# A change to a kernel

A Trainium2 kernel in raw Bass. Each change is traced through the code before it is run; then its result is given, and at the end why.

## The inputs

From the reference program:

~~~python
kernel_name = 'mk_xattn_ffn_d1_seqx_r4_8b3185'
~~~

The reference program's inputs, by name, type and shape:

~~~text
x: float32 [4, 512, 512]
ctx_512: float32 [4, 512, 128]
L0_xattn_q_norm_w: float32 [512]
L0_xattn_k_norm_w: float32 [128]
L0_xattn_w_out: float32 [512, 512]
L0_ffn_w_router: float32 [512, 128]
L0_ffn_w_gate: float32 [512, 2048]
L0_ffn_w_up: float32 [512, 2048]
L0_ffn_w_down: float32 [256, 512]
L0_ffn_amplitudes: float32 [128, 8, 2]
L0_ffn_expert_scale: float32 [128]
L0_ffn_shared_w_gate: float32 [512, 512]
L0_ffn_shared_w_up: float32 [512, 512]
L0_ffn_shared_w_down: float32 [512, 512]
~~~

## The kernel

This version passes the check below. Parts that the changes do not touch are left out, as marked.

~~~python
import math
from contextlib import ExitStack
import concourse.bass as bass
from concourse import mybir
class Plan:
    def __init__(self):
        self.steps = {"pe": [], "act": [], "dve": [], "pool": [], "sp": []}
        self.reached = {}
        self.sems = {}
        self.waited = {}
    def add(self, lane, name, issue):
        assert name not in self.reached, name
        self.steps[lane].append((issue, True))
        self.reached[name] = (self.sems[lane], sum(marks for _, marks in self.steps[lane]))
    def load(self, name, stream, count, issue):
        assert name not in self.reached, name
        sem, total = self.sems[stream]
        total += 16 * count
        self.sems[stream] = (sem, total)
        self.steps["sp"].append((lambda e, s=sem: issue(e, s), False))
        self.reached[name] = (sem, total)
    def need(self, engine, *names):
        for name in names:
            sem, count = self.reached[name]
            key = (id(engine), id(sem))
            if self.waited.get(key, 0) < count:
                engine.wait_ge(sem, count)
                self.waited[key] = count
    def run(self, lane, engine):
        for issue, marks in self.steps[lane]:
            last = issue(engine)
            if marks:
                last.then_inc(self.sems[lane], 1)
def attention_and_mixture_kernel(nc, x, ctx_in, q_norm_w, k_norm_w, w_out, w_router, w_gate, w_up,
# ... lines 35 to 39 left out
    P = 128
    B, T, C = x.shape
    KVW = ctx_in.shape[2]
    D = rope_cos.shape[1]
    HALF = D // 2
    KV = KVW // D
    G = C // D // KV
    TT = T // P
    NT = B * TT
    KC = C // P
    NC = B * KV
    NH = NC * G
    NE = w_router.shape[1]
    I = w_down.shape[0]
# ... lines 54 to 64 left out
    VS = PARTS + 2
# ... lines 66 to 68 left out
    LEAD = 6
    BASE = [sum(T - P * j for j in range(k)) for k in range(TT)]
    PW = sum(T - P * k for k in range(TT))
    XW = BASE[2]
    YW = PW - XW
    plan = Plan()
    need, add = plan.need, plan.add
    common = ExitStack()
    with common:
        def sb_in(stack):
            return lambda name, shape, dt=F32: stack.enter_context(nc.sbuf_tensor(name, shape, dt))
        sb = sb_in(common)
        x1 = sb("x1", [P, NT, C])
        raw = sb("raw", [P, KC, 2 * I])
# ... lines 83 to 92 left out
        sb = sb_in(att_mem)
        cos_t = sb("cos_t", [P, TT, D])
        sin_t = sb("sin_t", [P, TT, D])
        ident16 = sb("ident16", [P, P], BF16)
        mask_kq = sb("mask_kq", [P, P], BF16)
        mask_qk = sb("mask_qk", [P, T])
# ... lines 99 to 105 stand in the diff
        ssk = sb("ssk", [P, 2, TT])
        sc = sb("sc", [P, 2, 8, TT])
# ... lines 108 to 114 stand in the diff
        k_st = sb("k_st", [ROWS, KR, T], F32R)
        vp = sb("vp", [P, 2, TT, KV, VS], BF16)
        vr = sb("vr", [P, TT, KVW])
        mx = sb("mx", [P, 2, TT, G])
        mhl = sb("mhl", [P, 2, TT, 2 * G], F32R)
        m_t = sb("m_t", [2 * G, T], F32R)
        p32 = sb("p32", [P, 2, PW])
        p_h = sb("p_h", [P, 2, PW], F16)
        p_l = sb("p_l", [P, 2, PW], F16)
        osb = sb("osb", [P, 2, G, TT, VS])
        rinv = sb("rinv", [P, 2, G, TT])
        att = sb("att", [P, TT, P])
        o_h = sb("o_h", [P, KV, T], F32R)
        o_l = sb("o_l", [P, KV, T], F32R)
        wo_h = sb("wo_h", [P, KC, C], F32R)
        wo_l = sb("wo_l", [P, KC, C], F32R)
        att_mem.close()
        ffn_mem = ExitStack()
        sb = sb_in(ffn_mem)
        t_h = sb("t_h", [P, KC, NT * P], F32R)
        t_l = sb("t_l", [P, KC, NT * P], F32R)
        macc = sb("macc", [P, NT, I])
        w_h = sb("w_h", [P, 2, KC, 2 * I], F32R)
        w_l = sb("w_l", [P, 2, KC, 2 * I], F32R)
# ... lines 139 to 142 left out
        wt = sb("wt", [P, NT, NK])
# ... lines 144 to 148 left out
        wd_h = sb("wd_h", [P, I // P, C], F32R)
        wd_l = sb("wd_l", [P, I // P, C], F32R)
        first_mem = ExitStack()
        sb = sb_in(first_mem)
        rt_w = sb("rt_w", [P, KC, 2 * NE], F32R)
        xn = sb("xn", [P, 2, C])
# ... lines 155 to 164 left out
        sb = sb_in(last_mem)
        ws_h = sb("ws_h", [P, NS * I // P, C], F32R)
        ws_l = sb("ws_l", [P, NS * I // P, C], F32R)
# ... lines 168 to 177 left out
        y_bank = [bank[4], bank[5]]
        def sem(name):
            return common.enter_context(nc.semaphore(name))
# ... lines 181 to 190 stand in the diff
                e.memset(mask_qk[:], 0.0)
                e.memset(ident[:], 0.0)
                e.memset(ident16[:], 0.0)
# ... lines 194 to 196 left out
            def shapes(e):
                need(e, "zeroed")
                for m in (ident, ident16):
                    e.affine_select(out=m[:], in_=m[:], compare_op=ALU.not_equal, fill=1.0, base=0,
                                    pattern=[[-1, P]], channel_multiplier=1)
                e.affine_select(out=mask_kq[:], in_=mask_kq[:], compare_op=ALU.is_ge, fill=NEG,
                                base=0, pattern=[[1, P]], channel_multiplier=-1)
                tri = mask_qk[:, T - P:T]
                return e.affine_select(out=tri, in_=tri, compare_op=ALU.is_ge, fill=NEG,
# ... lines 206 to 218 left out
            def after_ones(e):
                need(e, "ones")
                return e.memset(half_neg, -0.5)
# ... lines 222 to 247 stand in the diff
            e.dma_start(cos_t[:], rope_cos.rearrange("(t p) d -> p t d", p=P)).then_inc(s, 16)
# ... lines 249 to 255 stand in the diff
                    need(e, ("ctx", b))
                    if b >= 2:
                        need(e, ("k_eps", b - 2))
                    if b >= 1:
# ... lines 260 to 266 stand in the diff
                if b >= 2:
                    need(e, ("k_tables", b - 2))
                return e.tensor_scalar(k_eps, ssk[:, r, :], EPS, None, ALU.add)
            add("pool", ("k_eps", b), eps)
            def power(e):
                need(e, ("k_eps", b))
# ... lines 273 to 298 stand in the diff
                need(e, ("agg", b, TT - 1), "consts")
                if b >= 2:
                    need(e, ("q_tables", b - 2))
# ... lines 302 to 307 left out
            def sq1(e):
                need(e, ("pow_b", b))
                return e.tensor_tensor(v1, var, r_ln, ALU.mult)
            add("pool", ("sq1", b), sq1)
            def sq2(e):
                need(e, ("sq1", b))
                return e.tensor_tensor(v2, v1, r_ln, ALU.mult)
            add("pool", ("sq2", b), sq2)
            def eps2(e):
                need(e, ("sq2", b))
                return e.tensor_scalar(v1, v2, EPS, None, ALU.add)
            add("pool", ("eps2", b), eps2)
            def pow_q(e):
                need(e, ("eps2", b))
                return e.tensor_tensor(s_rms, v1, half_neg[:, 0:TT], ALU.pow)
# ... lines 323 to 327 left out
            scaled_tables(b, "q", 0, s_q, ("scale_q", b), ("rope", b - 2, KV))
# ... lines 329 to 335 left out
                                           scale.unsqueeze(2).broadcast_to([P, TT, D]), ALU.mult)
                return last
            add("pool", (name + "_tables", b), tables)
# ... lines 339 to 352 stand in the diff
                else:
                    need(e, ("center", b, TT - 1), "tables_in")
                if prev >= 0:
                    need(e, ("rope", pb, pi))
                return e.tensor_tensor(rw_b[:, q], src, wb, ALU.mult)
            add("pool", ("rope_w", b, i), weigh)
            def cosine(e):
                need(e, ("rope_w", b, i), ("k_tables" if i == 0 else "q_tables", b))
                if prev >= 0:
# ... lines 362 to 390 stand in the diff
                if before:
                    need(e, before)
                for t in range(TT):
                    last = e.transpose(dst[:, t * P:(t + 1) * P], r1_b[:, q, t, :], ident[:])
                return last
            add("pe", ("turn", b, i), turn)
            def split_h(e):
                need(e, ("turn", b, i))
# ... lines 399 to 401 left out
            add("act", ("turned_h", b, i), split_h)
            def split_l(e):
                need(e, ("turned_h", b, i))
# ... lines 405 to 411 stand in the diff
                    def stack_k(e, s, j=j, c=c):
                        need(e, ("turned_l", b, i))
                        if c >= KR:
                            need(e, ("pass_b", (c - KR) * G + G - 1))
                        for row, part in ((0, turned_h), (D, turned_l), (2 * D, turned_h)):
                            e.dma_start(f32(k_st[row:row + D, c % KR, :]),
                                        f32(part[j * D:(j + 1) * D, q, :])).then_inc(s, 16)
                    plan.load(("k_st", c), f"k{c % KR}", 3, stack_k)
            else:
                c = b * KV + i - 1
                def stack_q(e, s):
                    need(e, ("turned_l", b, i))
                    if c >= QR:
                        need(e, ("pass_b", (c - QR) * G + G - 1))
                    for j in range(G):
                        for row, part in ((0, turned_h), (D, turned_h), (2 * D, turned_l)):
                            e.dma_start(f32(q_st[row:row + D, c % QR, j, :]),
                                        f32(part[j * D:(j + 1) * D, q, :])).then_inc(s, 16)
                plan.load(("q_st", c), f"q{c % QR}", 3 * G, stack_q)
            stacked = [("k_st", b * KV + j) for j in range(KV)] if i == 0 else [("q_st", b * KV + i - 1)]
            aliases[("stacked", n)] = stacked
        def values(b):
            r = b % 2
            part = lambda k: vp[:, r, :, :, k * D:(k + 1) * D]
            heads = lambda ap: ap.rearrange("p t (h d) -> p t h d", d=D)
            def v1(e):
                need(e, ("ctx", b))
# ... lines 439 to 457 stand in the diff
            def scores(e):
                need(e, ("k_st", c), ("q_st", c))
                if i >= 2:
                    need(e, ("max", (i - 2) // TT, (i - 2) % TT))
                w = max((t + 1) * P, 2 * P)
                return e.matmul(a_bank[i % 2][:, 0:w], q_st[0:MAXROW, c % QR, j, t * P:(t + 1) * P],
                                k_st[0:MAXROW, c % KR, 0:w], start=True, stop=True)
            add("pe", ("pass_a", n, t), scores)
        def row_max(n, t):
            c, j = n // G, n % G
            s, width = a_bank[(n * TT + t) % 2], (t + 1) * P
            def largest(e):
                need(e, ("pass_a", n, t), "masks")
                if c >= 2 and j == 0 and t == 0:
                    need(e, ("m_lo", c - 2))
# ... lines 473 to 492 stand in the diff
                    need(e, before)
                for t in range(TT):
                    last = e.transpose(dst[0:2 * G, t * P:(t + 1) * P], f32(mhl[:, r, t, :]), ident[:])
                return last
            add("pe", ("m_turn", c), m_turn)
            def m_out(e):
                need(e, ("m_turn", c))
                if c >= 1:
                    need(e, ("m_rows", c - 1))
                return e.activation(m_t[:], dst[0:2 * G, :], ACT.Copy)
            add("act", ("m_t", c), m_out)
            def rows(e, s):
                need(e, ("m_t", c))
                if c >= QR:
                    need(e, ("pass_b", (c - QR) * G + G - 1))
                for k in range(2):
                    e.dma_start(f32(q_st[MAXROW + k:MAXROW + k + 1, c % QR, :, :]),
                                f32(m_t[k * G:(k + 1) * G, :])).then_inc(s, 16)
            plan.load(("m_rows", c), f"m{r}", 2, rows)
        def pass_b(n):
            c, j, r = n // G, n % G, n % 2
            def tile_scores(e, k, out_ap, q0, mask_at):
                e.matmul(out_ap, k_st[:, c % KR, k * P:(k + 1) * P], q_st[:, c % QR, j, q0:T],
                         start=True, stop=True)
                return e.matmul(mask_at, ident16[:], mask_kq[:], start=False, stop=True,
                                skip_group_check=True)
            def scores_x(e):
                need(e, ("m_rows", c), "masks", "ones")
                if n >= 1:
                    need(e, ("exp_x16", n - 1))
                for k in range(2):
                    last = tile_scores(e, k, pair[:, BASE[k]:BASE[k] + T - k * P], k * P,
                                       pair[:, BASE[k]:BASE[k] + P])
                return last
            add("pe", ("pass_bx", n), scores_x)
            def scores_y(e):
                if n >= 1:
                    need(e, ("exp_y16", n - 1))
                tile_scores(e, 3, b_bank[:, P:3 * P], 2 * P, b_bank[:, 2 * P:3 * P])
                return tile_scores(e, 2, b_bank[:, 0:2 * P], 2 * P, b_bank[:, 0:P])
            add("pe", ("pass_b", n), scores_y)
            for name, src, at, width in (("x", pair, 0, XW), ("y", b_bank, XW, YW)):
                def exp32(e, name=name, src=src, at=at, width=width):
                    need(e, ("pass_bx" if name == "x" else "pass_b", n), "zeroed")
                    if n >= 2:
                        need(e, (f"p_l{name}", n - 2))
                    return e.activation(p32[:, r, at:at + width], src[:, 0:width], ACT.Exp,
                                        bias=log256, scale=SCALE)
                add("act", (f"exp_{name}32", n), exp32)
                def exp16(e, name=name, src=src, at=at, width=width):
                    if n >= 2:
                        need(e, ("pv", n - 2))
                    return e.activation(p_h[:, r, at:at + width], src[:, 0:width], ACT.Exp,
                                        bias=log256, scale=SCALE)
                add("act", (f"exp_{name}16", n), exp16)
        def low_part(n, name):
            r = n % 2
            cols = slice(0, XW) if name == "x" else slice(XW, PW)
            def low(e):
                need(e, (f"exp_{name}16", n))
# ... lines 553 to 564 stand in the diff
                    for k in range(t + 1):
                        for m, p in enumerate((p_h, p_l)):
                            at = BASE[k] + (t - k) * P
                            last = e.matmul(v_bank[:, t * VS:t * VS + VS - 1], p[:, r, at:at + P],
                                            vp[:, b % 2, k, kv, 0:VS - 1],
                                            start=(k == 0 and m == 0), stop=(k == t and m == 1))
                return last
            add("pe", ("pv", n), pv)
            def evacuate(e):
                need(e, ("pv", n))
                if c >= 2 and j == 0:
                    need(e, ("norm", c - 2))
                src = v_bank[:, 0:TT * VS].rearrange("p (t v) -> p t v", v=VS)[:, :, 0:VS - 1]
                return e.activation(osb[:, c % 2, j, :, 0:VS - 1], src, ACT.Copy)
            add("act", ("osb", n), evacuate)
        def combine(c):
            r, kv = c % 2, c % KV
            b = c // KV
            part = lambda k: osb[:, r, :, :, k * D:(k + 1) * D]
            dst = att[:].rearrange("p t (h d) -> p h t d", d=D)
            def inverse(e):
                need(e, ("osb", c * G + G - 1))
                if c >= 2:
                    need(e, ("norm", c - 2))
                return e.reciprocal(rinv[:, r], osb[:, r, :, :, PARTS])
            add("dve", ("rinv", c), inverse)
            def add12(e):
                need(e, ("osb", c * G + G - 1))
                return e.tensor_tensor(part(0), part(0), part(1), ALU.add)
            add("pool", ("add12", c), add12)
            def add3(e):
                need(e, ("add12", c))
                return e.tensor_tensor(part(0), part(0), part(2), ALU.add)
            add("pool", ("add3", c), add3)
            def norm(e):
# ... lines 600 to 602 left out
                return e.tensor_tensor(dst, part(0), rinv[:, r].unsqueeze(3).broadcast_to([P, G, TT, D]),
                                       ALU.mult)
            add("pool", ("norm", c), norm)
        def turn_out(c):
            r, kv, b = c % 2, c % KV, c // KV
            dst_m, before = take_m_bank(("o_l", c))
            def turn(e):
                need(e, ("norm", c), before)
# ... lines 611 to 613 left out
            add("pe", ("o_turn", c), turn)
            def split_h(e):
                need(e, ("o_turn", c))
                if b >= 1:
                    need(e, ("proj", b * TT - 1))
                return e.activation(o_h[:, kv, :], dst_m[:], ACT.Copy)
            add("act", ("o_h", c), split_h)
            def split_l(e):
                need(e, ("o_h", c))
# ... lines 623 to 631 stand in the diff
                for k in range(KC):
                    rows = slice(t * P, (t + 1) * P)
                    for m, (o, w) in enumerate(((o_h, wo_h), (o_h, wo_l), (o_l, wo_h))):
                        last = e.matmul(dst[:], o[:, k, rows], w[:, k, :], start=(k == 0 and m == 0),
                                        stop=(k == KC - 1 and m == 2))
# ... lines 637 to 651 stand in the diff
                    if before:
                        need(e, before)
                    for t in range(KC):
                        last = e.transpose(dst[:, t * P:(t + 1) * P], raw[:, t, k * P:(k + 1) * P],
                                           ident[:])
                    return last
                add("pe", ("wo_turn", k), turn)
                def split_h(e, k=k, dst=dst):
                    need(e, ("wo_turn", k))
                    return e.activation(wo_h[:, k, :], dst[:], ACT.Copy)
                add("act", ("wo_h", k), split_h)
# ... lines 663 to 674 stand in the diff
            add("dve", "amp_sq", square)
            def power(e):
                need(e, "amp_sq")
                return e.tensor_tensor(amp_s[:], amp[:, :, 0], amp[:, :, 1], ALU.add)
            add("dve", "amp_s", power)
            def total(e):
                need(e, "amp_s")
                return e.tensor_reduce(es[:, 1:2], amp_s[:], AX.X, ALU.add)
            add("dve", "amp_sum", total)
            def eps(e):
                need(e, "amp_sum")
                return e.tensor_scalar(es[:, 2:3], es[:, 1:2], EPS_FFN, None, ALU.add)
            add("dve", "amp_eps", eps)
            def inverse(e):
                need(e, "amp_eps")
                return e.reciprocal(es[:, 3:4], es[:, 2:3])
            add("dve", "amp_inv", inverse)
            def scaled(e):
# ... lines 693 to 699 stand in the diff
            for h in range(0, slots, 2):
                n = len(raw_uses)
                side = n % 2
                src = raw[:, 2 * side:2 * side + min(2, slots - h), :]
                def load(e, s, h=h, n=n, src=src):
                    need(e, ("wo_turn", KC - 1))
                    if n >= 2:
                        need(e, raw_uses[n - 2])
                    for dst, part in source(h, src):
                        e.dma_start(dst, part).then_inc(s, 16)
                plan.load((name, "raw", h), f"raw{side}", len(source(h, src)), load)
                for k in range(h, min(h + 2, slots)):
                    def split_h(e, k=k, h=h, src=src):
                        need(e, (name, "raw", h), *ready)
                        return e.activation(dst_h(k), src[:, k - h, :], ACT.Copy)
                    add("act", (name, "h", k), split_h)
                    def split_l(e, k=k, h=h, src=src):
                        need(e, (name, "h", k), *ready)
                        return e.tensor_tensor(dst_l(k), src[:, k - h, :], f32(dst_h(k)), ALU.subtract)
                    add("dve", (name, "l", k), split_l)
                raw_uses.append((name, "l", min(h + 1, slots - 1)))
        def chunk_weights(w):
# ... lines 722 to 725 left out
            ready = [("unit", w - 2, NT - 1)] if w >= 2 else attention_over
            split_weights(("w", w), source, lambda k: w_h[:, w % 2, k, :], lambda k: w_l[:, w % 2, k, :],
                          KC, ready)
        def router_weights():
            n = len(raw_uses)
            side = n % 2
            src = raw[:, 2 * side, :].rearrange("p (k n) -> p k n", n=NE)
            def load(e, s):
                if n >= 2:
                    need(e, raw_uses[n - 2])
                need(e, ("wo_turn", KC - 1))
                e.dma_start(src, w_router.rearrange("(k p) n -> p k n", p=P)).then_inc(s, 16)
            plan.load("rt_raw", f"raw{side}", 1, load)
            def split_h(e):
                need(e, "rt_raw", *attention_over)
                return e.activation(rt_w[:, :, 0:NE], src, ACT.Copy)
            add("act", "rt_h", split_h)
            def split_l(e):
                need(e, "rt_h")
                return e.tensor_tensor(rt_w[:, :, NE:2 * NE], src, f32(rt_w[:, :, 0:NE]), ALU.subtract)
            add("dve", "rt_l", split_l)
            raw_uses.append("rt_l")
        def down_weights():
            def source_of(m):
                return lambda h, dst: [(dst, m[h * P:(h + 2) * P, :].rearrange("(k p) n -> p k n", p=P))]
            split_weights("wd", source_of(w_down), lambda k: wd_h[:, k, :], lambda k: wd_l[:, k, :],
                          I // P, attention_over)
            split_weights("ws", source_of(shared_w_down), lambda k: ws_h[:, k, :],
                          lambda k: ws_l[:, k, :], NS * I // P, [("wt", NT - 1), ("cf_t", NT - 1)])
        f_items, y_items, g_items = [], [], []
        def take(items, banks, reader):
            items.append(reader)
            n = len(items) - 1
            return banks[n % len(banks)], (items[n - len(banks)] if n >= len(banks) else None)
        def normalize(g):
            r = g % 2
            def bn(e):
                need(e, ("x1", g), *attention_over)
                return e.bn_stats(st2[:, r, :], x1[:, g, :])
            add("dve", ("bn2", g), bn)
            def agg(e):
# ... lines 767 to 781 left out
            def norm(e):
# ... lines 783 to 788 left out
        def turn_x(g):
            r = g % 2
            dst, before = take(f_items, f_bank, ("t_l", g))
            view = dst[:].rearrange("p (k n) -> p k n", n=P)
            cols = slice(g * P, (g + 1) * P)
            def turn(e):
# ... lines 795 to 805 left out
            def split_l(e):
# ... lines 807 to 809 left out
        def route(g):
            r = g % 2
            dst, before = take(y_items, y_bank, ("logits", g))
# ... lines 813 to 896 left out
        def mix_weights(g):
            r = g % 2
            dst, before = take(f_items, f_bank, ("cf_t", g))
            def turn(e):
# ... lines 901 to 922 left out
        def unit(w, g):
            n = len(g_items)
            r = n % 2
            dst, before = take(g_items, g_bank, ("gb", w, g))
# ... lines 927 to 946 left out
            def first(e):
# ... lines 948 to 976 left out
        def turn_down(g):
            r = g % 2
            blocks = [("m", k) for k in range(I // P)] + [("s", k) for k in range(NS * I // P)]
            for half in range(2):
                part = blocks[half * 3:half * 3 + 3]
                dst, before = take(f_items, f_bank, ("d_l", g, half))
                def turn(e, part=part, dst=dst, before=before):
                    need(e, ("gb", NW - 1, g), ("gb", NW - 2, g), ("acc", NK - 1, g))
                    if before:
                        need(e, before)
                    for i, (kind, k) in enumerate(part):
                        src = macc[:, g, k * P:(k + 1) * P] if kind == "m" else hs[:, r, k * P:(k + 1) * P]
                        last = e.transpose(dst[:, i * P:(i + 1) * P], src, ident[:])
                    return last
                name = ("d_turn", g) if half else ("d_turn0", g)
                add("pe", name, turn)
# ... lines 993 to 1000 left out
                def split_l(e, half=half, view=view, rows=rows):
# ... lines 1002 to 1005 left out
                add("dve", ("d_l", g, half), split_l)
        def down(g):
            r = g % 2
            dst, before = take(y_items, y_bank, ("done", g))
            weights = ([(wd_h[:, k, :], wd_l[:, k, :]) for k in range(I // P)]
                       + [(ws_h[:, k, :], ws_l[:, k, :]) for k in range(NS * I // P)])
            def mm(e):
                need(e, ("d_l", g, 1), ("d_l", g, 0), ("wd", "l", I // P - 1),
                     ("ws", "l", NS * I // P - 1), before)
# ... lines 1015 to 1020 left out
            def finish(e):
                need(e, ("down", g))
                return e.tensor_tensor(x1[:, g, :], x1[:, g, :], dst[:], ALU.add)
            add("dve", ("done", g), finish)
            def store(e, s):
                need(e, ("done", g))
                b, t = g // TT, g % TT
                e.dma_start(out[b, t * P:(t + 1) * P, :], x1[:, g, :]).then_inc(s, 16)
            plan.load(("stored", g), f"out{g % 2}", 1, store)
        aliases = {}
        plain_need = plan.need
        def need_with_aliases(engine, *names):
            for name in names:
# ... lines 1034 to 1102 stand in the diff
            if 0 <= tick + 4 < NT:
                normalize(tick + 4)
            if 0 <= tick + 3 < NT:
                turn_x(tick + 3)
            if 0 <= tick < NT:
                mix_weights(tick)
            if 0 <= tick + 2 < NT:
                route(tick + 2)
            if 0 <= tick < NT:
# ... lines 1112 to 1114 left out
        for w in range(1, NK):
            for g in range(NT):
# ... lines 1117 to 1122 left out
        for g in range(NT + 1):
            if g < NT:
# ... lines 1125 to 1131 left out
        def finish_all(e, s):
            need(e, ("stored", NT - 1), ("stored", NT - 2))
        plan.load("end", "out0", 0, finish_all)
        with nc.Block() as block:
            @block.sync
            def _(e):
                plan.run("sp", e)
            @block.gpsimd
            def _(e):
                plan.run("pool", e)
            @block.scalar
            def _(e):
                plan.run("act", e)
            @block.vector
            def _(e):
                plan.run("dve", e)
            @block.tensor
            def _(e):
                plan.run("pe", e)
# ... lines 1151 to 1161 left out
def kernel(**inputs):
# ... lines 1163 to 1169 left out
    for name, a in given + [("rope_cos", cos), ("rope_sin", sin)]:
        arrays[f"in_{name}"] = a
        args.append(nc.dram_tensor(f"in_{name}", a.shape, mybir.dt.from_np(a.dtype),
                                   kind="ExternalInput").ap())
    shape = given[0][1].shape
    args.append(nc.dram_tensor("out", shape, mybir.dt.float32, kind="ExternalOutput").ap())
# ... lines 1176 to 1178 left out
~~~

## The check

Each version is built for the chip and then run in the instruction-level simulator with its race detector on. The run must end, and the outputs must be finite and agree with the reference within bounds. A version can fail by a data race, a semaphore race, a deadlock, NaN or inf, wrong values, a read of memory that it has not written, or a refusal by the build. The simulator fills memory that was never written with NaN and refuses most reads of bytes that still belong to an earlier tile.

## Change 1, to the kernel above

~~~diff
--- before.py
+++ after.py
@@ -99,7 +99,7 @@
         junk = sb("junk", [P, TT, KVW], BF16)
         wq_b = sb("wq_b", [P, C])
         wk_b = sb("wk_b", [P, KVW])
-        xc = sb("xc", [P, 2, TT, C])
+        xc = sb("xc", [P, TT, C])
         ct = sb("ct", [P, 2, TT, KVW])
         stats = sb("stats", [P, 2, TT, 6])
         mv = sb("mv", [P, 2, TT, 2])
@@ -108,7 +108,7 @@
         csq = sb("csq", [P, 2, 2, 2, TT, D])
         rw_b = sb("rw_b", [P, 2, TT, P])
         r1_b = sb("r1_b", [P, 2, TT, P])
-        r2_b = sb("r2_b", [P, TT, P])
+        r2_b = sb("r2_b", [P, 2, TT, P])
         turned_h = sb("turned_h", [P, 2, T], F32R)
         turned_l = sb("turned_l", [P, 2, T], F32R)
         q_st = sb("q_st", [ROWS, QR, G, T], F32R)
@@ -181,10 +181,19 @@
         for lane in plan.steps:
             plan.sems[lane] = sem(f"{lane}_done")
         for stream in (["consts", "wo", "amps", "router", "out0", "out1", "raw0", "raw1", "m0", "m1"]
-                       + [f"x{t}" for t in range(TT)] + ["x_b1", "c_b0", "c_b1"]
+                       + [f"x{t}" for t in range(TT)] + [f"x_b{b}" for b in range(1, B)] + ["c_b0", "c_b1"]
                        + [f"q{i}" for i in range(QR)] + [f"k{i}" for i in range(KR)]):
             plan.sems[stream] = (sem(f"{stream}_landed"), 0)
         f32 = lambda ap: ap.bitcast(F32)
+        queue = []
+        def fill(name, issue):
+            queue.append((name, issue))
+        def fill_gap(steps=1):
+            for _ in range(min(steps, len(queue))):
+                add("dve", *queue.pop(0))
+        def settle(name):
+            while any(name == waiting for waiting, _ in queue):
+                fill_gap()
         def constants():
             def masks(e):
                 e.memset(log256, PBIAS)
@@ -222,26 +231,24 @@
             add("pool", "consts", after_ones)
         def load_batch(b, what):
             r = b % 2
-            def tile_of_x(t):
-                def go(e, s):
-                    e.dma_start(xc[:, r, t, :], x[b, t * P:(t + 1) * P, :]).then_inc(s, 16)
-                return go
             def load_ctx(e, s):
                 if b >= 2:
                     need(e, ("v3", b - 2), ("rope_w", b - 2, 0))
                 e.dma_start(ct[:, r], ctx_in[b].rearrange("(t p) n -> p t n", p=P)).then_inc(s, 16)
             def load_x(e, s):
-                if b >= 2:
-                    need(e, ("x1", (b - 2) * TT + TT - 1))
-                e.dma_start(xc[:, r], x[b].rearrange("(t p) n -> p t n", p=P)).then_inc(s, 16)
+                e.dma_start(x1[:, b * TT:(b + 1) * TT, :],
+                            x[b].rearrange("(t p) n -> p t n", p=P)).then_inc(s, 16)
+            def tile_of_x(t):
+                def go(e, s):
+                    e.dma_start(x1[:, t, :], x[b, t * P:(t + 1) * P, :]).then_inc(s, 16)
+                return go
             if what == "ctx":
                 plan.load(("ctx", b), f"c_b{r}", 1, load_ctx)
             elif b == 0:
                 for t in range(TT):
                     plan.load(("x", b, t), f"x{t}", 1, tile_of_x(t))
             else:
-                stream = "x_b1" if r else "x0"
-                plan.load(("x", b, 0), stream, 1, load_x)
+                plan.load(("x", b, 0), f"x_b{b}", 1, load_x)
                 for t in range(1, TT):
                     plan.reached[("x", b, t)] = plan.reached[("x", b, 0)]
         def load_constants(e, s):
@@ -249,7 +256,7 @@
             e.dma_start(sin_t[:], rope_sin.rearrange("(t p) d -> p t d", p=P)).then_inc(s, 16)
             e.dma_start(wk_b[:], k_norm_w.partition_broadcast(P)).then_inc(s, 16)
             e.dma_start(wq_b[:], q_norm_w.partition_broadcast(P)).then_inc(s, 16)
-        def key_scale(b):
+        def key_squares(b):
             r = b % 2
             for t in range(TT):
                 def ssq(e, t=t):
@@ -260,7 +267,10 @@
                         need(e, ("ssq", b - 1, t))
                     return e.tensor_tensor_reduce(junk[:, t, :], ct[:, r, t, :], ct[:, r, t, :],
                                                   1.0 / KVW, 0.0, ALU.mult, ALU.add, ssk[:, r, t:t + 1])
-                add("dve", ("ssq", b, t), ssq)
+                fill(("ssq", b, t), ssq)
+        def key_scale(b):
+            r = b % 2
+            settle(("ssq", b, TT - 1))
             k_eps, r_k = sc[:, r, 1, :], sc[:, r, 3, :]
             def eps(e):
                 need(e, ("ssq", b, TT - 1), "consts")
@@ -273,26 +283,33 @@
                 return e.tensor_tensor(r_k, k_eps, half_neg[:, 0:TT], ALU.pow)
             add("pool", ("k_pow", b), power)
             scaled_tables(b, "k", 1, r_k, ("k_pow", b), ("rope", b - 2, 0))
-        def query_scale(b):
+        def moments(b):
             r = b % 2
             for t in range(TT):
                 def bn(e, t=t):
                     need(e, ("x", b, t))
-                    return e.bn_stats(stats[:, r, t, :], xc[:, r, t, :])
-                add("dve", ("bn", b, t), bn)
+                    return e.bn_stats(stats[:, r, t, :], x1[:, b * TT + t, :])
+                fill(("bn", b, t), bn)
             for t in range(TT):
                 def agg(e, t=t):
                     need(e, ("bn", b, t))
                     if b >= 2 and t == 0:
-                        need(e, ("eps2", b - 2))
+                        need(e, ("eps2", b - 2), ("center", b - 2, TT - 1))
                     return e.bn_aggr(mv[:, r, t, :], stats[:, r, t, :])
-                add("dve", ("agg", b, t), agg)
+                fill(("agg", b, t), agg)
+        def center_x(b):
+            r = b % 2
             for t in range(TT):
                 def center(e, t=t):
                     need(e, ("agg", b, t))
-                    return e.tensor_scalar(xc[:, r, t, :], xc[:, r, t, :], mv[:, r, t, 0:1], None,
+                    if b >= 1:
+                        need(e, ("rope_w", b - 1, KV))
+                    return e.tensor_scalar(xc[:, t, :], x1[:, b * TT + t, :], mv[:, r, t, 0:1], None,
                                            ALU.subtract)
-                add("dve", ("center", b, t), center)
+                fill(("center", b, t), center)
+        def query_scale(b):
+            r = b % 2
+            settle(("agg", b, TT - 1))
             var = mv[:, r, :, 1]
             v_eps, r_ln, v1, v2, s_rms, s_q = (sc[:, r, i, :] for i in (0, 2, 4, 5, 6, 7))
             def eps1(e):
@@ -339,14 +356,17 @@
         def rope(b, i):
             r, n = b % 2, b * (KV + 1) + i
             q = n % 2
-            src = ct[:, r] if i == 0 else xc[:, r, :, (i - 1) * P:i * P]
+            src = ct[:, r] if i == 0 else xc[:, :, (i - 1) * P:i * P]
             w = wk_b[:] if i == 0 else wq_b[:, (i - 1) * P:i * P]
             cs, sn = csq[:, r, 1 if i == 0 else 0, 0], csq[:, r, 1 if i == 0 else 0, 1]
             wb = w.unsqueeze(1).broadcast_to([P, TT, P])
             heads = lambda ap: ap.rearrange("p t (h d) -> p t h d", d=D)
             prev = n - 2
             pb, pi = prev // (KV + 1), prev % (KV + 1)
-            lb, li = (n - 1) // (KV + 1), (n - 1) % (KV + 1)
+            if prev >= 0:
+                settle(("rope", pb, pi))
+            if i == 1:
+                settle(("center", b, TT - 1))
             def weigh(e):
                 if i == 0:
                     need(e, ("ctx", b), "tables_in")
@@ -362,29 +382,34 @@
                     need(e, ("turn", pb, pi))
                 return e.tensor_tensor(heads(r1_b[:, q]), heads(rw_b[:, q]),
                                        cs.unsqueeze(2).broadcast_to([P, TT, P // D, D]), ALU.mult)
-            add("dve", ("rope_c", b, i), cosine)
             def sine(e):
                 need(e, ("rope_w", b, i), ("k_tables" if i == 0 else "q_tables", b))
-                if n >= 1:
-                    need(e, ("rope", lb, li))
+                if prev >= 0:
+                    need(e, ("rope", pb, pi))
                 for lo, hi in ((0, HALF), (HALF, 0)):
                     last = e.tensor_tensor(
-                        heads(r2_b[:])[:, :, :, lo:lo + HALF], heads(rw_b[:, q])[:, :, :, hi:hi + HALF],
+                        heads(r2_b[:, q])[:, :, :, lo:lo + HALF], heads(rw_b[:, q])[:, :, :, hi:hi + HALF],
                         sn[:, :, lo:lo + HALF].unsqueeze(2).broadcast_to([P, TT, P // D, HALF]), ALU.mult)
                 return last
             add("pool", ("rope_s", b, i), sine)
             def total(e):
                 need(e, ("rope_c", b, i), ("rope_s", b, i))
-                return e.tensor_tensor(r1_b[:, q], r1_b[:, q], r2_b[:], ALU.add)
-            add("dve", ("rope", b, i), total)
+                return e.tensor_tensor(r1_b[:, q], r1_b[:, q], r2_b[:, q], ALU.add)
+            def on_vector():
+                fill(("rope_c", b, i), cosine)
+                fill(("rope", b, i), total)
+            later[("rope", b, i)] = on_vector
         m_items = []
         def take_m_bank(reader):
             m_items.append(reader)
             n = len(m_items) - 1
+            if n >= 2:
+                settle(m_items[n - 2])
             return m_bank[n % 2], (m_items[n - 2] if n >= 2 else None)
         def turn_in(b, i):
             n = b * (KV + 1) + i
             q = n % 2
+            settle(("rope", b, i))
             dst, before = take_m_bank(("turned_l", b, i))
             def turn(e):
                 need(e, ("rope", b, i), "masks")
@@ -405,7 +430,7 @@
                 if n >= 2:
                     need(e, ("stacked", n - 2))
                 return e.tensor_tensor(turned_l[:, q, :], dst[:], f32(turned_h[:, q, :]), ALU.subtract)
-            add("dve", ("turned_l", b, i), split_l)
+            fill(("turned_l", b, i), split_l)
             if i == 0:
                 for j in range(KV):
                     c = b * KV + j
@@ -439,19 +464,19 @@
                 if b >= 2:
                     need(e, ("pv", (b - 1) * KV * G - 1))
                 return e.tensor_copy(part(0), heads(ct[:, r]))
-            add("dve", ("v1", b), v1)
+            fill(("v1", b), v1)
             def rest(e):
                 need(e, ("v1", b))
                 return e.tensor_tensor(heads(vr[:]), heads(ct[:, r]), part(0), ALU.subtract)
-            add("dve", ("vr", b), rest)
+            fill(("vr", b), rest)
             def v2(e):
                 need(e, ("vr", b))
                 return e.tensor_copy(part(1), heads(vr[:]))
-            add("dve", ("v2", b), v2)
+            fill(("v2", b), v2)
             def v3(e):
                 need(e, ("v2", b))
                 return e.tensor_tensor(part(2), heads(vr[:]), part(1), ALU.subtract)
-            add("dve", ("v3", b), v3)
+            fill(("v3", b), v3)
         def pass_a(n, t):
             c, j = n // G, n % G
             i = n * TT + t
@@ -473,20 +498,23 @@
                 return e.tensor_tensor_reduce(s[:, 0:width], s[:, 0:width], mask_qk[:, T - width:T],
                                               1.0, -3e38, ALU.add, ALU.max, mx[:, c % 2, t, j:j + 1])
             add("dve", ("max", n, t), largest)
-        def maxima(c):
+        def maxima(c, part):
             r = c % 2
             hi, lo = mhl[:, r, :, 0:G], mhl[:, r, :, G:2 * G]
-            dst, before = take_m_bank(("m_t", c))
             def m_hi(e):
                 need(e, ("max", c * G + G - 1, TT - 1))
                 if c >= 2:
                     need(e, ("m_turn", c - 2))
                 return e.tensor_scalar(hi, mx[:, r], -1.0, None, ALU.mult)
-            add("dve", ("m_hi", c), m_hi)
+            if part == "split":
+                add("dve", ("m_hi", c), m_hi)
             def m_lo(e):
                 need(e, ("m_hi", c))
                 return e.scalar_tensor_tensor(lo, mx[:, r], -1.0, f32(hi), ALU.mult, ALU.subtract)
-            add("dve", ("m_lo", c), m_lo)
+            if part == "split":
+                add("dve", ("m_lo", c), m_lo)
+                return
+            dst, before = take_m_bank(("m_t", c))
             def m_turn(e):
                 need(e, ("m_lo", c), "masks")
                 if before:
@@ -553,12 +581,12 @@
                 if n >= 2:
                     need(e, ("pv", n - 2))
                 return e.tensor_tensor(p_l[:, r, cols], p32[:, r, cols], p_h[:, r, cols], ALU.subtract)
-            add("dve", (f"p_l{name}", n), low)
+            add("dve" if name == "x" else "pool", (f"p_l{name}", n), low)
         def value_product(n):
             c, j, r = n // G, n % G, n % 2
             b, kv = c // KV, c % KV
             def pv(e):
-                need(e, ("p_ly", n), ("v3", b))
+                need(e, ("p_lx", n), ("p_ly", n), ("v3", b))
                 if n >= 1:
                     need(e, ("osb", n - 1))
                 for t in range(TT):
@@ -623,9 +651,10 @@
                 if b >= 1:
                     need(e, ("proj", b * TT - 1))
                 return e.tensor_tensor(o_l[:, kv, :], dst_m[:], f32(o_h[:, kv, :]), ALU.subtract)
-            add("dve", ("o_l", c), split_l)
+            fill(("o_l", c), split_l)
         def project(g):
             b, t = g // TT, g % TT
+            settle(("o_l", b * KV + KV - 1))
             dst, before = take_m_bank(("x1", g))
             def proj(e):
                 need(e, ("o_l", b * KV + KV - 1), before, ("wo_l", KC - 1))
@@ -637,15 +666,16 @@
                 return last
             add("pe", ("proj", g), proj)
             def residual(e):
-                need(e, ("proj", g))
-                return e.scalar_tensor_tensor(x1[:, g, :], dst[:], mv[:, b % 2, t, 0:1],
-                                              xc[:, b % 2, t, :], ALU.add, ALU.add)
-            add("dve", ("x1", g), residual)
-        def output_weights():
+                need(e, ("proj", g), ("center", b, t))
+                return e.tensor_tensor(x1[:, g, :], x1[:, g, :], dst[:], ALU.add)
+            fill(("x1", g), residual)
+        def output_weights(what):
             def load(e, s):
                 e.dma_start(raw[:], w_out.rearrange("(t p) n -> p t n", p=P)).then_inc(s, 16)
-            plan.load("wo_raw", "wo", 1, load)
-            for k in range(KC):
+            if what == "load":
+                plan.load("wo_raw", "wo", 1, load)
+                return
+            for k in (what,):
                 dst, before = take_m_bank(("wo_l", k))
                 def turn(e, k=k, dst=dst, before=before):
                     need(e, "wo_raw", "masks")
@@ -663,12 +693,14 @@
                 def split_l(e, k=k, dst=dst):
                     need(e, ("wo_h", k))
                     return e.tensor_tensor(wo_l[:, k, :], dst[:], f32(wo_h[:, k, :]), ALU.subtract)
-                add("dve", ("wo_l", k), split_l)
-        def mixture_table():
+                fill(("wo_l", k), split_l)
+        def mixture_table(what):
             def load(e, s):
                 e.dma_start(amp[:], amplitudes).then_inc(s, 16)
                 e.dma_start(es[:, 0:1], expert_scale.rearrange("(e o) -> e o", o=1)).then_inc(s, 16)
-            plan.load("amps", "amps", 2, load)
+            if what == "load":
+                plan.load("amps", "amps", 2, load)
+                return
             def square(e):
                 need(e, "amps")
                 return e.tensor_tensor(amp[:], amp[:], amp[:], ALU.mult)
@@ -693,7 +725,7 @@
                 need(e, "amp_inv")
                 return e.tensor_scalar(mixs[:], amp_s[:], es[:, 3:4], es[:, 0:1], ALU.mult, ALU.mult)
             add("dve", "mixs", scaled)
-        attention_over = [("x1", NT - 1), ("proj", NT - 1), ("p_ly", NH - 1), ("norm", NC - 1),
+        attention_over = [("x1", NT - 1), ("proj", NT - 1), ("p_lx", NH - 1), ("p_ly", NH - 1), ("norm", NC - 1),
                           ("osb", NH - 1), ("m_rows", NC - 1)]
         raw_uses = []
         def split_weights(name, source, dst_h, dst_l, slots, ready):
@@ -1034,69 +1066,74 @@
                 for real in aliases.get(name, [name]):
                     plain_need(engine, real)
         need = need_with_aliases
+        later = {}
         constants()
         load_batch(0, "ctx")
         load_batch(0, "x")
         plan.load("tables_in", "consts", 4, load_constants)
-        output_weights()
-        mixture_table()
         load_batch(1, "ctx")
         load_batch(1, "x")
-        for n in range(-15, NH + 14):
+        mixture_table("load")
+        output_weights("load")
+        for n in range(-16, NH + 14):
+            ahead, behind = 0 <= n + LEAD < NH, 0 <= n - 1 < NH
+            if 0 <= n < NH:
+                pass_b(n)
+            if 0 <= n - 2 < NH:
+                value_product(n - 2)
+            for c in range(NC):
+                if n == c * G - 2:
+                    maxima(c, "turn")
+            if behind:
+                low_part(n - 1, "x")
+                low_part(n - 1, "y")
+            for t in range(TT):
+                if ahead:
+                    pass_a(n + LEAD, t)
+                    row_max(n + LEAD, t)
+                fill_gap(1 + (len(queue) > 8) if ahead or behind else len(queue))
+            for c in range(NC):
+                if n == c * G - 3:
+                    maxima(c, "split")
             for b in range(B):
                 first = b * KV * G
-                if b >= 2 and n == first - 15:
+                if b >= 2 and n == first - 20:
                     load_batch(b, "ctx")
-                if b >= 2 and n == first - 10:
                     load_batch(b, "x")
-                if n == first - 14:
+                if n == max(first - 20, -16):
+                    key_squares(b)
+                    moments(b)
+                if n == first - 16:
                     key_scale(b)
+                    query_scale(b)
+                if n == first - 15:
+                    center_x(b)
+                    rope(b, 0)
+                    later[("rope", b, 0)]()
+                    values(b)
                 if n == first - 13:
-                    rope(b, 0)
-                if n == first - 12:
                     turn_in(b, 0)
-                    values(b)
-                if n == first - 9:
-                    query_scale(b)
             for c in range(NC):
                 b, i = c // KV, c % KV + 1
-                late = 1 if i == 1 else 0
-                if n == c * G - 10 + late:
+                if n == c * G - 12:
                     rope(b, i)
-                if n == c * G - 9 + late:
+                if n == c * G - 12:
+                    later[("rope", b, i)]()
+                if n == c * G - 9:
                     turn_in(b, i)
-            for c in range(NC):
-                if n == c * G - 2:
-                    maxima(c)
-            if 0 <= n < NH:
-                pass_b(n)
-            ahead, behind = 0 <= n + LEAD < NH, 0 <= n - 1 < NH
-            if ahead:
-                for t in (0, 1):
-                    pass_a(n + LEAD, t)
-                row_max(n + LEAD, 0)
-            if behind:
-                low_part(n - 1, "x")
-            if 0 <= n - 2 < NH:
-                value_product(n - 2)
-            if ahead:
-                for t in (2, 3):
-                    pass_a(n + LEAD, t)
-                row_max(n + LEAD, 1)
-                row_max(n + LEAD, 2)
-            if behind:
-                low_part(n - 1, "y")
-            if ahead:
-                row_max(n + LEAD, 3)
             for c in range(NC):
                 if n == c * G + 6:
                     combine(c)
                 if n == c * G + 8:
                     turn_out(c)
-            for b in range(B):
-                for t in range(TT):
-                    if n == (b + 1) * KV * G + 5 + t // 2:
-                        project(b * TT + t)
+            for g in range(NT):
+                if n == (g // TT + 1) * KV * G + 5 + g % TT:
+                    project(g)
+            if n == -4:
+                mixture_table("compute")
+            if 0 <= n < KC:
+                output_weights(n)
+        fill_gap(len(queue))
         chunk_weights(0)
         router_weights()
         for tick in range(-4, NT):
~~~

### Trace

1. The hunks, in order.
- `xc` drops its batch axis; `r2_b` gains a two-slot axis.
- Streams become `x_b1..x_b{B-1}`; `queue`, `fill`, `fill_gap`, `settle` are added for the vector lane.
- x is loaded into `x1`, with no wait for b>=2.
- `key_squares`, `moments`, `center_x` are split out of the scale functions.
- `rope` uses `r2_b[:, q]`; its vector parts become deferred. `take_m_bank` settles the reader two back.
- `turned_l`, values, `o_l`, `x1`, `wo_l` become fills. `maxima` is split in two.
- `p_ly` moves to Pool; `pv` and `attention_over` also name `p_lx`.
- `residual` adds PSUM into `x1` in place.
- The main loop is reordered.

2. Shapes. `src=ct[:, r]` is multiplied by P columns, so KVW=128; `(i-1)*P` gives C=KV*128, hence G*D=128 and KV*D=128. With TT=4 and four `VS` blocks in one bank, D=32 and G=KV=KC=4 fit. Batch b starts at head 16b. Space: `xc` loses 8 KiB, `r2_b` gains 2 KiB, so no growth.

3. Builder logic. `need` runs when lanes are emitted, after all names are registered, so a missing name at plan time is no error. If every need names something added earlier in the plan, no cycle can form; the work is to find the exceptions. `settle` silently does nothing for a name not yet filled, so each call must follow its fill.

4. x into `x1`. Each batch writes its own slice `x1[:, b*TT:(b+1)*TT, :]`, never used before, in `common` memory. The load order is ("x", b) -> `bn` -> `agg` -> `center`. `residual` overwrites it and has `need(e, ("proj", g), ("center", b, t))`; that covers both earlier readers. Operands are one SBUF and one PSUM tensor, which the Trainium skill allows VectorE. The value is x + projection, as before with mean plus centred x. Each `x_b{b}` has one DMA, so no mixed count.

5. Single `xc`. Is the prior batch still being read? `center` for b>=1 needs ("rope_w", b-1, KV). That rope has c=4b-1 and is planned at n=16b-16; `center_x(b)` at 16b-15. It is earlier in plan and last among the `xc` readers on the Pool lane. `rope(b,1)` at 16b-12 settles ("center", b, 3). `mv` reuse waits on center(b-2) and eps2(b-2).

6. First trips. n=-16: `max(0-20,-16)` runs `key_squares(0)` and `moments(0)`, then the scale functions settle ssq and agg. n=-15: center, rope(0,0), values. n=-13: turn_in(0,0). n=-12: rope(0,1). n=-9: turn_in(0,1). pass_a(0) comes at n=-6. For b=1 the squares come at -4, its scales at 0. For b=2, n=12 loads ctx after v3(0), long drained by the early `len(queue)` gaps.

7. Rope slots. Sequence: (b,0) at 16b-15, then (b,1..4) at 16b-12, -8, -4, 0. `cosine` needs turn(prev): for (b,1) that is turn(b-1,4) at 16b-13; for (b,2) turn(b,0) at 16b-13; for (b,0) turn(b-1,3) at 16b-17. All earlier. `r2_b[q]` is rewritten only after ("rope", pb, pi), its reader.

8. Order of turns: at n=16b+3 both turn_in(b+1,0) and turn_in(b,4) fire, and the `for b` loop puts k first. The slots q differ, and stacked(n-2) names are (b,3) and (b,2), both planned. But SP then issues `k_st(4b+4..4b+7)` before `q_st(4b+3)`. `stack_k` waits on `pass_b((c-KR)*G+G-1)`. With KR=8 the latest is pass_b(16b-1), already planned. With KR=7 it is pass_b(16b+3), whose preceding pass_a reaches head 16b+8, still c=4b+2: safe. With KR=6 it is pass_b(16b+7), behind pass_a(16b+12) on PE, which needs q_st(4b+3) stuck behind it on SP: a cycle. KR's definition is left out, so this cannot be asserted.

9. `q_st(c)` at 4c-9 waits for pass_b((c-QR)*4+3). PE places pass_a(4c) at 4c-6, so QR=2 would need pass_b(4c-5) and could not work before either; with QR=3 it is pass_b(4c-9), planned first in that iteration.

10. Maxima. Split at n=4c-3 needs max(4c+3,3); `row_max(n+6)` of that same trip precedes it. Turn at 4c-2, m_rows before pass_b(4c). c=0: n=-3 and -2, in range.

11. Low part. `p_ly` on Pool reads `p32` and `p_h`, both SBUF. Its count is now on another semaphore than `p_lx`, and `pv` names both; exp32 waits `p_l{name}` of n-2, and exp16 waits pv(n-2). On PE, pass_b(n) precedes pv(n-2), and needs exp16(n-1), hence pv(n-3): no cycle.

12. A need that does point forward: turn_out(4b) at 16b+8 gives `o_h` a wait on proj(4b-1), planned later in the same trip. Does that proj wait on o_l(4b) through its bank? Its item is preceded by o_l(4b) and, two back, by ("x1", 4b-2) from n=16b+7, so it waits on x1(4b-2), which was queued ahead of o_l(4b) and is settled first. PE therefore reaches proj(4b-1) and ACT resumes.

13. Values: v1(b) needs pv(16b-17), planned at n=16b-15 before the fill. `wo_l(0..3)` are filled at n=0..3 and precede every o_l in the FIFO, so they are out of it after project's settle at the latest. The last project is at NH+8, inside NH+13, and `fill_gap(len(queue))` empties the rest before the FFN. Reused memory: p32 readers are now both in `attention_over`; rope, center and value readers precede the final x1 on the vector lane.

14. Weighing. The printed dependencies close. The riskiest new access is the in-place `x1` update, closed by ("center", b, t). The remaining exposure is the k-before-q order on SP, harmful only for an unseen small KR. The forecast is a pass, with deadlock as the main alternative.

Verdict before the run: it passes the check (chance of passing: 70 in 100).

### Result

The version passed the check.

## Why change 1 passed

A near version failed with a data race:

~~~text
RaceCondition: Single-core race (core 0)
READ(p_l) without proper synchronization with prior op WRITE(p_l) which is DVE instruction #806, but this READ is only synchronized with DVE instructions through #805.
Prior Instruction I-3922 : DVE TensorTensor wait:S[act_done]>=337 out=[dt.float16@p_l_set+1280:[[2560, 128], [1, 896]]] in=[dt.float32@p32_set+1280:[[2560, 128], [1, 896]], dt.float16@p_h_set+1280:[[2560, 128], [1, 896]]] op=AluOpType.subtract  update:S[dve_done]++1
[cut]
~~~

From that version to this one:

~~~diff
--- before.py
+++ after.py
@@ -587,5 +587,5 @@
             b, kv = c // KV, c % KV
             def pv(e):
-                need(e, ("p_ly", n), ("v3", b))
+                need(e, ("p_lx", n), ("p_ly", n), ("v3", b))
                 if n >= 1:
                     need(e, ("osb", n - 1))
@@ -726,5 +726,5 @@
                 return e.tensor_scalar(mixs[:], amp_s[:], es[:, 3:4], es[:, 0:1], ALU.mult, ALU.mult)
             add("dve", "mixs", scaled)
-        attention_over = [("x1", NT - 1), ("proj", NT - 1), ("p_ly", NH - 1), ("norm", NC - 1),
+        attention_over = [("x1", NT - 1), ("proj", NT - 1), ("p_lx", NH - 1), ("p_ly", NH - 1), ("norm", NC - 1),
                           ("osb", NH - 1), ("m_rows", NC - 1)]
         raw_uses = []
~~~

The change moves only half of the low-part subtraction: `add("dve" if name == "x" else "pool", (f"p_l{name}", n), low)`. Before it, both halves were added to `dve`, x first, and `pv` waited only on ("p_ly", n). Since `reached` holds a count on the lane's semaphore, the y count also covered the earlier x write. That shared count protected `p_l`.

With y on Pool, its count is on `pool_done` and says nothing about VectorE's x write of the same head. `pv` reads both halves of `p_l`, so here `need(e, ("p_lx", n), ("p_ly", n), ("v3", b))` names both.

The near version keeps ("p_ly", n) alone. Its message blames DVE instruction #806, a subtract into `p_l` at offset 1280 with width 896. With T=512 and P=128, XW is 512+384=896 and PW is 1280, so this is the x half of slot 1, for an odd n. The read was covered only through #805. The message does not print the reader; likely it is a `pv` matmul.

The deciding rule is in the code (`need` waits on one lane's count), backed by the Trainium skill's architecture page: engines run in parallel and synchronize only through semaphores. On a chip the near version could feed stale `p_l` values to the matmul (not run).

The trace in hindsight. The forecast was right. Step 11 decided it: `p_ly`'s "count is now on another semaphore than `p_lx`, and `pv` names both", which is the pair the near version breaks. Step 14 ranked the `x1` update as riskiest; no run shown tests that.



Step 8 rested on left-out lines: KR is not printed, and a small KR would have closed a cycle; the result settles that doubt for the value used. Step 9 likewise reasoned over an unprinted QR. Step 2 took TT=4 and inferred KV; the message's 896 and 2560 (twice 1280) agree with TT=4.

To carry over. When one of two producers on an engine moves to another engine, check each consumer that waited only on the later one: its count no longer covers the other, unless the later one itself waited for it; where nothing else covers it, name both.
